# A change to a kernel

A Trainium2 kernel in Tile for eight cores. Each change is traced through the code before it is run; then its result is given, and at the end why.

## The inputs

From the reference program:

~~~python
kernel_name = 'mk_decoder_preln_d1_seqx_r4_f9f6ab'
~~~

The reference program's inputs, by name, type and shape, before any split over the cores:

~~~text
x: bfloat16 [8, 256, 256]
ctx_1024: bfloat16 [8, 256, 256]
L0_attn_Wq: bfloat16 [256, 256]
L0_attn_bq: bfloat16 [256]
L0_attn_Wk: bfloat16 [256, 256]
L0_attn_bk: bfloat16 [256]
L0_attn_Wv: bfloat16 [256, 256]
L0_attn_bv: bfloat16 [256]
L0_attn_Wo: bfloat16 [256, 256]
L0_attn_bo: bfloat16 [256]
L0_xattn_Wq: bfloat16 [256, 256]
L0_xattn_Wk: bfloat16 [256, 256]
L0_xattn_Wv: bfloat16 [256, 256]
L0_xattn_Wfc: bfloat16 [256, 256]
L0_ffn_gamma: bfloat16 [256]
L0_ffn_beta: bfloat16 [256]
L0_ffn_Wg: bfloat16 [8, 256]
L0_ffn_W1: bfloat16 [8, 256, 1024]
L0_ffn_b1: bfloat16 [8, 1024]
L0_ffn_W2: bfloat16 [8, 1024, 256]
L0_ffn_b2: bfloat16 [8, 256]
~~~

## The kernel

This version passes the check below. Lines that stand in the diff are not repeated here, as marked.

~~~python
import numpy as np
import ml_dtypes
from concourse import bass, mybir
F32 = mybir.dt.float32
BF = mybir.dt.bfloat16
I32 = mybir.dt.int32
U32 = mybir.dt.uint32
AF = mybir.ActivationFunctionType
OP = mybir.AluOpType
AX = mybir.AxisListType
ET = mybir.EngineType
P = 128
EPS = 1e-5
W = 256
def input_shard_spec():
    ax = ("core_a", "core_b", "hbm")
    return {"x": (ax, None, None), "ctx_1024": (ax, None, None)}
def kernel(tc, ins, outs):
    nc = tc.nc
# ... lines 20 to 26 stand in the diff
    V, S, G, T, SY = nc.vector, nc.scalar, nc.gpsimd, nc.tensor, nc.sync
    g = lambda n: ins["L0_" + n]
    cb_ = np.zeros((P, 392), np.float32)
    cb_[:, 0:128] = np.eye(128)
    cb_[:, 128:256] = np.kron(np.eye(8), np.ones((16, 16)))
    cb_[:, 256:264] = np.kron(np.eye(8), np.ones((16, 1)))
    cb_[:, 264:392] = np.triu(np.ones((128, 128)), 1)
    cdram = nc.inline_tensor(cb_.astype(ml_dtypes.bfloat16), name="consts_bf")
    iodram = nc.inline_tensor(np.tile(np.arange(1, W + 1), (P, 1)).astype(ml_dtypes.bfloat16), name="consts_io")
    def bank(dt=F32, shape=None):
        return ps.tile(shape or [P, 512], dt, name="bank", tag="bank")
    def ld(eng, name, shape, src, dt=BF):
        t = sb.tile(shape, dt, name=name)
        eng.dma_start(out=t[:], in_=src)
        return t
    nat = lambda ap: ap.rearrange("(t p) d -> p t d", p=P)
    row = lambda ap: ap.rearrange("(o d) -> o d", o=1)
    S.preload_act_table_set("natural_log_exp_and_others")
    with tc.manual_schedule():
        xs = ld(SY, "xs", [P, 2, 256], nat(ins["x"][0, :, :]))
        cst = ld(S, "cst", [P, 392], cdram[:, :])
        ident, ltri = cst[:, 0:128], cst[:, 264:392]
        wk_n = ld(SY, "wk_n", [P, 2, 256], nat(g("attn_Wk")[:, :]))
        wq_n = ld(SY, "wq_n", [P, 2, 256], nat(g("attn_Wq")[:, :]))
        wv_n = ld(SY, "wv_n", [P, 2, 256], nat(g("attn_Wv")[:, :]))
        cx = ld(SY, "cx", [P, 2, 256], nat(ins["ctx_1024"][0, :, :]))
        wo_n = ld(SY, "wo_n", [P, 2, 256], nat(g("attn_Wo")[:, :]))
        wkv = sb.tile([P, 2, 2, 256], BF, name="wkv")
        SY.dma_start(out=wkv[:, :, 0, :], in_=nat(g("xattn_Wk")[:, :]))
# ... lines 56 to 88 stand in the diff
                T.matmul(pw[:], ones[:, 0:P], ones[:], start=True, stop=True)
        def transp(src, ts=(0, 1), pt=None):
            pt = pt or bank(BF, [P, 2, 256])
            for t in ts:
                for k in range(2):
                    T.transpose(pt[:, k, t * P:(t + 1) * P], src[:, t, k * P:(k + 1) * P], ident)
            return pt
        def rsq(dst, src, bias, tag):
            l = rot.tile(list(src.shape), F32, name="l", tag="rsq" + tag)
            S.activation(l[:], src, AF.Ln, bias=bias)
# ... lines 99 to 105 stand in the diff
        sts = []
        for t in range(2):
            st = rot.tile([P, 6], F32, name="st")
            V.bn_stats(st[:], xs[:, t, :])
            sts.append(st)
        for t in range(2):
# ... lines 112 to 117 stand in the diff
        S.copy(wqT[:], pt[:])
        for t in range(2):
            V.tensor_scalar(h[:, t, :], xs[:, t, :], mv[:, t, 0:1], rstd[:, t:t + 1], OP.subtract, OP.mult)
        ph_ = bank(BF, [P, 2, 256])
# ... lines 122 to 141 stand in the diff
        m_ = T2("phi_m", dt=F32)
# ... lines 143 to 323 stand in the diff
        nq = sb.tile([P, 2], F32, name="nq")
        rn = sb.tile([P, 2], F32, name="rn")
# ... lines 326 to 339 stand in the diff
                for k in range(2):
                    T.matmul(pr[:, t, 0:8], cT[:, k, tt], gT[:, j, k, :], start=(j + k == 0), stop=False)
            for j in range(2):
                for k in range(2):
# ... lines 344 to 353 stand in the diff
        for t in range(2):
            S.activation(rn[:, t:t + 1], rn[:, t:t + 1], AF.Exp, scale=-0.5, bias=lb1[:, t:t + 1])
# ... lines 356 to 370 stand in the diff
            V.scalar_tensor_tensor(lg[:, t, :], r0[:, t, :], s2[:, t:t + 1], cbias, OP.mult, OP.add)
        for t in range(2):
# ... lines 373 to 392 stand in the diff
        V.scalar_tensor_tensor(pos[:], pp[:, 0:16].rearrange("p (t e) -> p t e", t=2), 1.0, sel[:], OP.add, OP.mult)
        ci = sb.tile([1, 8], I32, name="ci")
        V.tensor_scalar(ci[0:1, :], pp[0:1, 16:24], 1.0, None, OP.max)
        WHY = "sums of 0/1 selections of this core's 256 tokens"
        engs = {"pe": (T, ET.PE), "act": (S, ET.Activation), "dve": (V, ET.DVE)}
        r1, r2 = {}, {}
        def load_counts(key):
            eng, et = engs[key]
            k1, kw, k2 = eng.to_reg(1), eng.to_reg(W), eng.to_reg(2)
            _, cnt = nc.values_load_multi_w_load_instructions(ci[0:1, :], engines=[et], min_val=1, max_val=256, skip_runtime_bounds_check_because=WHY)
            for e in range(8):
                r1[key, e], r2[key, e] = eng.shape_register(e), eng.shape_register(8 + e)
            u = [(k1, k1)] * 3
            for e in range(0, 8, 2):
                eng.move_shape(
                    [r1[key, e], r2[key, e], r1[key, e + 1], r2[key, e + 1]],
                    [s for c in (cnt[e], cnt[e + 1]) for s in ([(k1, c)] + u, [(k1, c), (kw, k2)] + u[:2])],
                )
        def d1(ap, key, e):
            return ap.shape_from_register(r1[key, e])
        def d2(ap, key, e):
            return ap.shape_from_register(r2[key, e])
        ye = [T2(f"ye{i}", W) for i in range(2)]
        for y in ye:
            G.memset(y[:], 0.0)
        fsel = sb.tile([P, 8, W], BF, name="fsel")
# ... lines 419 to 425 stand in the diff
        def gather_mm(e, pm_):
            px = bank(F32, [P, 2, W])
            for k in range(2):
                for t in range(2):
                    T.matmul(d1(px[:, k, :], "pe", e), z[:, t, k * P:(k + 1) * P], d1(pm_[:, t, :], "pe", e), start=(t == 0), stop=(t == 1))
            return px
        def gather_ev(e, px):
            xg = rot.tile([P, 2, W], BF, name="xg", bufs=2)
            for k in range(2):
                V.tensor_scalar(d1(xg[:, k, :], "dve", e), d1(px[:, k, :], "dve", e), gam[:, k:k + 1], bet[:, k:k + 1], OP.mult, OP.add)
            return xg
# ... lines 437 to 450 stand in the diff
            hh = rot.tile([P, 8, W], BF, name="hh", bufs=2)
            for b in range(4):
                ph = bank(F32, [P, 2, W])
                T.matmul(d2(ph[:], "pe", e), b1t[:, e, :], d2(fsel[:, 2 * b:2 * b + 2, :], "pe", e), start=True, stop=False, skip_group_check=True)
                for j in range(2):
                    f = 2 * b + j
                    for k in range(2):
                        T.matmul(d1(ph[:, j, :], "pe", e), w1[e][:, k, f * P:(f + 1) * P], d1(xg[:, k, :], "pe", e), start=False, stop=(k == 1), skip_group_check=True)
                S.activation(d2(hh[:, 2 * b:2 * b + 2, :], "act", e), d2(ph[:], "act", e), AF.Gelu_apprx_tanh)
            return hh
        def l2(e, hh):
            py = bank(F32, [P, 2, W])
            for d in range(2):
                for f in range(8):
                    T.matmul(d1(py[:, d, :], "pe", e), w2[e][:, f, d * P:(d + 1) * P], d1(hh[:, f, :], "pe", e), start=(f == 0), stop=(f == 7))
            V.tensor_copy(d2(ye[e % 2][:], "dve", e), d2(py[:], "dve", e))
        def back_t(e):
            pt = bank(BF, [P, 2, 256])
# ... lines 469 to 474 stand in the diff
        def back_mm(e, ys, gs_):
# ... lines 476 to 498 stand in the diff
        V.tensor_tensor(gt[:, 1, :], gt[:, 0, :], ex[:, :, 1], OP.mult)
# ... lines 500 to 536 stand in the diff
    every = sb.tile([P, 8, 512], BF, name="every")
    with tc.collective(replica_groups=[list(range(8))], shared_outs=[every[:]], sems=1) as cc:
        (recv,) = cc.sems
        cc.remote_dma_broadcast_einops(every[:], fin[:].rearrange("p t d -> p (t d)"), remote_sem=recv, repeat="R p f -> S p R f")
        cc.wait_inc(recv, 16, acquire=[every[:]])
    for b in range(8):
        SY.dma_start(out=out[b, :, :].rearrange("(t p) d -> p t d", p=P), in_=every[:, b, :].rearrange("p (t d) -> p t d", t=2))
~~~

## The check

Each version is built for the chip and then run in the instruction-level simulator with its race detector on. The run must end, and the outputs must be finite and agree with the reference within bounds. A version can fail by a data race, a semaphore race, a deadlock, NaN or inf, wrong values, a read of memory that it has not written, or a refusal by the build. The simulator fills memory that was never written with NaN and refuses most reads of bytes that still belong to an earlier tile. Tile gives a tile its slot at its first write; tiles of one tag take their slots in the order in which the code first writes them, while other ready work may be reordered; a deadlock over slots is found when the kernel is built. The race detector takes semaphore waits and drains, with what follows from them, as order. Queue order serves between TensorE's matmuls and transposes, except in the row-tile case below; on another engine it does not order a compute instruction's write after an earlier compute instruction's read, whatever the distance. It also counts as data races, when nothing orders them, two engines on one PSUM bank and 32-partition quadrant, reads included; two matmuls from different row tiles of one tiling mode into one bank and quadrant; and two Pool instructions in which different Q7 cores both read or both write the same 16 partitions, the cores being counted from each operand's start partition. A wait on an engine's compute instruction covers its earlier compute instructions. Most reads of SBUF or PSUM bytes last written under another tensor's name are refused, padding included.

## Change 1, to the kernel above

~~~diff
--- before.py
+++ after.py
@@ -20,7 +20,7 @@
     with (
         tc.sbuf_pool(name="sb", bufs=1) as sb,
         tc.sbuf_pool(name="rot", bufs=4) as rot,
-        tc.psum_pool(name="ps", bufs=7) as ps,
+        tc.psum_pool(name="ps", bufs=6) as ps,
     ):
         body(tc, nc, ins, outs[0], sb, rot, ps)
 def body(tc, nc, ins, out, sb, rot, ps):
@@ -56,33 +56,44 @@
         SY.dma_start(out=wkv[:, :, 1, :], in_=nat(g("xattn_Wv")[:, :]))
         qm = sb.tile([P, 2, 2, 256], BF, name="qm")
         SY.dma_start(out=qm[:, :, 0, :], in_=nat(g("xattn_Wq")[:, :]))
-        wfc = ld(SY, "wfc", [P, 2, 256], nat(g("xattn_Wfc")[:, :]))
+        wfc = sb.tile([P, 2, 264], BF, name="wfc")
+        SY.dma_start(out=wfc[:, :, 0:256], in_=nat(g("xattn_Wfc")[:, :]))
         iota = ld(SY, "iota", [P, W], iodram[:, :])
-        brow = sb.tile([1, 4, 256], BF, name="brow")
+        ones = sb.tile([P, 512], BF, name="ones")
+        V.memset(ones[:, 0:256], 1.0)
+        brow = sb.tile([P, 4, 256], BF, name="brow")
+        V.memset(brow[:], 0.0)
+        V.memset(ones[:, 256:512], 1.0)
+        vin = sb.tile([P, 256], BF, name="vin")
+        V.memset(vin[:], 0.0)
+        b2n = sb.tile([P, 256], BF, name="b2n")
+        V.memset(b2n[:], 0.0)
         for i, n in enumerate(["attn_bk", "attn_bq", "attn_bv", "attn_bo"]):
             G.dma_start(out=brow[0:1, i, :], in_=row(g(n)[:]))
-        vin = sb.tile([10, 256], BF, name="vin")
         G.dma_start(out=vin[0:8, :], in_=g("ffn_Wg")[:, :])
         G.dma_start(out=vin[8:9, :], in_=row(g("ffn_gamma")[:]))
         G.dma_start(out=vin[9:10, :], in_=row(g("ffn_beta")[:]))
         b1t = sb.tile([P, 8, P], BF, name="b1t")
         V.memset(b1t[:], 0.0)
         G.dma_start(out=b1t[0:8, :, :], in_=g("ffn_b1")[:, :].rearrange("e (k f) -> k e f", f=P))
-        b2n = sb.tile([8, 256], BF, name="b2n")
-        G.dma_start(out=b2n[:], in_=g("ffn_b2")[:, :])
+        G.dma_start(out=b2n[0:8, :], in_=g("ffn_b2")[:, :])
         w1 = [sb.tile([P, 2, 1024], BF, name=f"w1_{e}") for e in range(8)]
         w2 = [sb.tile([P, 8, 256], BF, name=f"w2_{e}") for e in range(8)]
         for e in range(8):
             SY.dma_start(out=w1[e][:], in_=g("ffn_W1")[e, :, :].rearrange("(k p) f -> p k f", p=P))
             SY.dma_start(out=w2[e][:], in_=g("ffn_W2")[e, :, :].rearrange("(k p) d -> p k d", p=P))
-        ones = sb.tile([P, 512], BF, name="ones")
-        V.memset(ones[:], 1.0)
+        onef = sb.tile([P, P], F32, name="onef")
+        V.memset(onef[:], 1.0)
+        boc = sb.tile([P, 256], BF, name="boc")
+        V.memset(boc[:], 0.0)
+        gate = sb.tile([P, 2, P], BF, name="gate")
+        V.memset(gate[:], 0.0)
         def cb(name, val):
             t = sb.tile([P, 1], F32, name=name)
             V.memset(t[:], float(val))
             return t[:]
         LN16 = float(0.5 * np.log(65536.0))
-        c_eps, c_eps10, c_ln16 = cb("c_eps", EPS), cb("c_eps10", 1e-10 / 1.00001), cb("c_ln16", LN16)
+        c_eps, c_eps10, c_ln16, c_den = cb("c_eps", EPS), cb("c_eps10", 1e-10 / 1.00001), cb("c_ln16", LN16), cb("c_den", 1e-6)
         def warm(n):
             pw = bank()
             for _ in range(n):
@@ -99,7 +110,7 @@
             S.activation(dst, l[:], AF.Exp, scale=-0.5)
         def T2(name, w=256, dt=BF):
             return sb.tile([P, 2, w], dt, name=name)
-        warm(7)
+        warm(6)
         mv = sb.tile([P, 2, 2], F32, name="mv")
         rstd = sb.tile([P, 2], F32, name="rstd")
         h, hT, xc = T2("h"), T2("hT"), T2("xc")
@@ -112,6 +123,7 @@
             V.bn_aggr(mv[:, t, :], sts[t][:])
         rsq(rstd[:], mv[:, :, 1], c_eps, "a")
         wkT, wqT, wvT, woT, wocT = T2("wkT"), T2("wqT"), T2("wvT"), T2("woT"), T2("wocT")
+        wfT, wxqT, cT = T2("wfT"), T2("wxqT"), T2("cT")
         pt = transp(wk_n)
         S.copy(wkT[:], pt[:])
         pt = transp(wq_n)
@@ -122,20 +134,22 @@
         for t in range(2):
             transp(h, (t,), ph_)
             V.tensor_copy(hT[:, :, t * P:(t + 1) * P], ph_[:, :, t * P:(t + 1) * P])
-        for t in range(2):
-            G.tensor_scalar(xc[:, t, :], xs[:, t, :], mv[:, t, 0:1], None, OP.subtract)
         pt = transp(wv_n)
-        V.tensor_copy(wvT[:], pt[:])
+        S.copy(wvT[:], pt[:])
+        pt = transp(cx)
+        S.copy(cT[:], pt[:])
         ks, vs, qT = T2("ks"), T2("vs"), T2("qT")
         pk = [bank() for _ in range(2)]
         pq = bank(F32, [P, 2, 256])
-        o1 = ones[0:1, 0:P]
-        for t in range(2):
-            T.matmul(pk[t][:, 0:256], o1, brow[:, 0, :], start=True, stop=False)
-            for k in range(2):
-                T.matmul(pk[t][:, 0:256], hT[:, k, t * P:(t + 1) * P], wkT[:, k, :], start=False, stop=(k == 1))
-        for m in range(2):
-            T.matmul(pq[:, m, :], brow[:, 1, m * P:(m + 1) * P], ones[0:1, 0:256], start=True, stop=False)
+        o1 = ones[:, 0:P]
+        for j, wT in ((0, wkT), (1, wvT)):
+            for t in range(2):
+                dst = pk[t][:, j * 256:(j + 1) * 256]
+                T.matmul(dst, o1, brow[:, 2 * j, :], start=True, stop=False)
+                for k in range(2):
+                    T.matmul(dst, hT[:, k, t * P:(t + 1) * P], wT[:, k, :], start=False, stop=(k == 1))
+        for m in range(2):
+            T.matmul(pq[:, m, :], brow[:, 1, m * P:(m + 1) * P], ones[:, 0:256], start=True, stop=False)
             for k in range(2):
                 T.matmul(pq[:, m, :], wqT[:, k, m * P:(m + 1) * P], hT[:, k, :], start=False, stop=(k == 1))
         e_ = T2("phi_e", dt=F32)
@@ -143,181 +157,128 @@
         for t in range(2):
             V.tensor_scalar(m_[:, t, :], pk[t][:, 0:256], 0.0, None, OP.min)
             S.activation(e_[:, t, :], m_[:, t, :], AF.Exp)
+        for t in range(2):
+            S.copy(vs[:, t, :], pk[t][:, 256:512])
         eq, rq = T2("eq", dt=F32), T2("rq", dt=F32)
         S.activation(rq[:], pq[:], AF.Relu, scale=-1.0)
         S.activation(eq[:], rq[:], AF.Exp, scale=-1.0)
-        pv = bank(F32, [P, 2, 256])
-        for t in range(2):
-            T.matmul(pv[:, t, :], o1, brow[:, 2, :], start=True, stop=False)
-            for k in range(2):
-                T.matmul(pv[:, t, :], hT[:, k, t * P:(t + 1) * P], wvT[:, k, :], start=False, stop=(k == 1))
         for t in range(2):
             V.scalar_tensor_tensor(ks[:, t, :], pk[t][:, 0:256], 1.0, e_[:, t, :], OP.add, OP.max)
-        V.tensor_copy(vs[:], pv[:])
-        cT = T2("cT")
-        ptc = transp(cx)
-        V.tensor_copy(cT[:], ptc[:])
         pto = transp(wo_n)
-        pwm = bank()
+        small = ps.tile([P, 256], F32, name="small", tag="small", bufs=1)
         for k in range(2):
             for c in range(2):
-                T.matmul(pwm[:, k:k + 1], wo_n[:, c, k * P:(k + 1) * P], ones[:, 0:1], start=(c == 0), stop=(c == 1))
-        kvm = sb.tile([P, 2, 136], BF, name="kvm")
-        pzs = []
-        for m in range(2):
-            pz = bank()
-            for t in range(2):
-                T.matmul(pz[:, 0:128], ks[:, t, m * P:(m + 1) * P], vs[:, t, m * P:(m + 1) * P], start=(t == 0), stop=(t == 1))
-            for t in range(2):
-                T.matmul(pz[:, 128:136], ks[:, t, m * P:(m + 1) * P], ones[:, 0:8], start=(t == 0), stop=(t == 1))
-            pzs.append(pz)
-        V.scalar_tensor_tensor(qT[:], pq[:], 1.0, eq[:], OP.add, OP.max)
-        for m in range(2):
-            V.tensor_tensor(kvm[:, m, :], pzs[m][:, 0:136], cst[:, 128:264], OP.mult)
-        S.copy(woT[:], pto[:])
+                T.matmul(small[:, k:k + 1], wo_n[:, c, k * P:(k + 1) * P], ones[:, 0:1], start=(c == 0), stop=(c == 1))
+        for k in range(2):
+            T.matmul(small[:, 16 + k * 10:26 + k * 10], vin[:, k * P:(k + 1) * P], ident[:, 0:10], start=True, stop=True)
+        pc = [bank() for _ in range(2)]
+        for t in range(2):
+            for k in range(2):
+                T.matmul(pc[t][:], cT[:, k, t * P:(t + 1) * P], wkv[:, k, :, :].rearrange("p a b -> p (a b)"), start=(k == 0), stop=(k == 1))
+        cols = sb.tile([P, 2, 10], F32, name="cols")
+        V.tensor_copy(cols[:], small[:, 16:36].rearrange("p (k e) -> p k e", k=2))
         wom = sb.tile([P, 2], F32, name="wom")
-        S.mul(wom[:], pwm[:, 0:2], 1.0 / 256)
+        V.tensor_scalar(wom[:], small[:, 0:2], 1.0 / 256, None, OP.mult)
+        V.tensor_copy(woT[:], pto[:])
+        gam = sb.tile([P, 2], F32, name="gam")
+        gb = sb.tile([P, 2, 16], F32, name="gb")
+        G.tensor_scalar(gam[:], cols[:, :, 8], float(1.00001 ** -0.5), None, OP.mult)
+        bet = cols[:, :, 9]
+        for k in range(2):
+            G.tensor_scalar(gb[:, k, 0:8], cols[:, k, 0:8], gam[:, k:k + 1], None, OP.mult)
+            G.tensor_scalar(gb[:, k, 8:16], cols[:, k, 0:8], cols[:, k, 9:10], None, OP.mult)
+        for t in range(2):
+            G.tensor_scalar(xc[:, t, :], xs[:, t, :], mv[:, t, 0:1], None, OP.subtract)
+        bom = sb.tile([1, 8], F32, name="bom")
+        V.bn_stats(bom[:, 0:6], brow[0:1, 3, :])
+        V.bn_aggr(bom[:, 6:8], bom[:, 0:6])
+        V.tensor_scalar(boc[0:1, :], brow[0:1, 3, :], bom[:, 6:7], None, OP.subtract)
+        io8 = sb.tile([P, 8], F32, name="io8")
+        V.tensor_scalar(io8[:], iota[:, 0:8], -1.0, None, OP.add)
+        kvm = sb.tile([P, 2, 2, P], BF, name="kvm")
+        pz = bank(F32, [P, 2, 2, P])
+        for m in range(2):
+            for j, r in ((0, vs), (1, None)):
+                for t in range(2):
+                    rhs = ones[:, 0:P] if r is None else r[:, t, m * P:(m + 1) * P]
+                    T.matmul(pz[:, m, j, :], ks[:, t, m * P:(m + 1) * P], rhs, start=(t == 0), stop=(t == 1))
+        mask = cst[:, 128:256].unsqueeze(1).to_broadcast([P, 2, P])
+        for m in range(2):
+            V.tensor_tensor(kvm[:, m, :, :], pz[:, m, :, :], mask, OP.mult)
+        for k in range(2):
+            T.matmul(small[:, 48:64], onef[:], gb[:, k, :], start=(k == 0), stop=(k == 1))
+        ptf = transp(wfc[:, :, 0:256])
+        nk = sb.tile([P, 2], F32, name="nk")
+        rk = sb.tile([P, 2], BF, name="rk")
+        for t in range(2):
+            junk = rot.tile([P, 256], F32, name="junk")
+            S.activation(junk[:], pc[t][:, 0:256], AF.Square, accum_out=nk[:, t:t + 1])
+        for m in range(2):
+            V.scalar_tensor_tensor(qT[:, m, :], pq[:, m, :], 1.0, eq[:, m, :], OP.add, OP.max)
+        gsb = sb.tile([P, 16], F32, name="gsb")
+        V.tensor_copy(gsb[:], small[:, 48:64])
+        cbias = gsb[:, 8:16]
+        V.tensor_scalar(nk[:], nk[:], 1e-24, None, OP.max)
+        oT = T2("oT")
+        ld_, rd = T2("ld_", dt=F32), T2("rd", dt=F32)
+        pns = []
+        for m in range(2):
+            pn = bank(F32, [P, 2, 256])
+            for j in (1, 0):
+                T.matmul(pn[:, j, :], kvm[:, m, j, :], qT[:, m, :], start=True, stop=True)
+            pns.append(pn)
+        for m in range(2):
+            S.activation(ld_[:, m, :], pns[m][:, 1, :], AF.Ln, bias=c_den)
+            S.activation(rd[:, m, :], ld_[:, m, :], AF.Exp, scale=-1.0)
+        S.activation(nk[:], nk[:], AF.Ln, scale=65536.0)
+        S.activation(rk[:], nk[:], AF.Exp, scale=-0.5, bias=c_ln16)
         for k in range(2):
             G.tensor_scalar(wocT[:, k, :], woT[:, k, :], wom[:, k:k + 1], None, OP.subtract)
-        boc = sb.tile([1, 256], BF, name="boc")
-        bom = sb.tile([1, 2], F32, name="bom")
-        junkb = sb.tile([1, 256], F32, name="junkb")
-        S.activation(junkb[:], brow[:, 3, :], AF.Copy, scale=1.0 / 256, accum_out=bom[:, 0:1])
-        G.tensor_scalar(boc[:], brow[:, 3, :], bom[:, 0:1], None, OP.subtract)
-        pc = [bank() for _ in range(2)]
+        gcen = sb.tile([P, 2, 8], F32, name="gcen")
+        gT = sb.tile([P, 2, 2, 8], BF, name="gT")
+        V.tensor_copy(wfT[:], ptf[:])
         for k in range(2):
-            T.matmul(pc[0][:], cT[:, k, 0:P], wkv[:, k, :, :].rearrange("p a b -> p (a b)"), start=(k == 0), stop=(k == 1))
-        o, oT = T2("o"), T2("oT")
-        po_ = bank(BF, [P, 2, 256])
-        pns = []
-        for t in range(2):
-            pn = bank()
-            pnv = pn[:, 0:272].rearrange("p (m c) -> p m c", m=2)
-            for m in range(2):
-                T.matmul(pnv[:, m, :], qT[:, m, t * P:(t + 1) * P], kvm[:, m, :], start=True, stop=True)
-            pns.append(pnv)
-        for k in range(2):
-            T.matmul(pc[1][:], cT[:, k, P:2 * P], wkv[:, k, :, :].rearrange("p a b -> p (a b)"), start=(k == 0), stop=(k == 1))
-        rs = []
-        for t in range(2):
-            r = rot.tile([P, 2, 8], F32, name="rden")
-            V.tensor_scalar(r[:], pns[t][:, :, 128:136], 1e-6, None, OP.add)
-            rs.append(r)
-        r2s = []
-        for t in range(2):
-            r2 = rot.tile([P, 2, 8], F32, name="rden2")
-            V.reciprocal(r2[:], rs[t][:])
-            r2s.append(r2)
-        nk = sb.tile([P, 2], F32, name="nk")
-        rk = sb.tile([P, 2], F32, name="rk")
-        for t in range(2):
-            for m in range(2):
-                V.tensor_tensor(
-                    o[:, t, m * P:(m + 1) * P].rearrange("p (h e) -> p h e", e=16),
-                    pns[t][:, m, 0:128].rearrange("p (h e) -> p h e", e=16),
-                    r2s[t][:, m, :].unsqueeze(2).to_broadcast([P, 8, 16]),
-                    OP.mult,
-                )
-            junk = rot.tile([P, 256], F32, name="junk")
-            S.activation(junk[:], pc[t][:, 0:256], AF.Square, accum_out=nk[:, t:t + 1])
-            transp(o, (t,), po_)
-            V.tensor_copy(oT[:, :, t * P:(t + 1) * P], po_[:, :, t * P:(t + 1) * P])
+            V.scalar_tensor_tensor(gcen[:, k, :], gsb[:, 0:8], -1.0 / 256, gb[:, k, 0:8], OP.mult, OP.add)
+        V.tensor_copy(gT[:, 0, :, :], gcen[:])
+        V.tensor_tensor(gT[:, 1, :, :], gcen[:], gT[:, 0, :, :], OP.subtract)
+        prod = T2("prod")
+        for t in range(2):
+            vv = rot.tile([P, 256], F32, name="vv")
+            V.tensor_tensor(prod[:, t, :], pc[t][:, 0:256], pc[t][:, 256:512], OP.mult)
+        for m in range(2):
+            V.tensor_tensor(oT[:, m, :], pns[m][:, 0, :], rd[:, m, :], OP.mult)
+        for m in range(2):
+            for t in range(2):
+                T.matmul(small[:, 96 + m:97 + m], prod[:, t, m * P:(m + 1) * P], rk[:, t:t + 1], start=(t == 0), stop=(t == 1))
+        for m in range(2):
+            for j in range(2):
+                for k in range(2):
+                    T.matmul(small[:, 64 + m * 8:72 + m * 8], wfT[:, k, m * P:(m + 1) * P], gT[:, j, k, :], start=(j + k == 0), stop=(j + k == 2))
+        ptx = transp(qm[:, :, 0, :])
+        kvc = sb.tile([P, 2], F32, name="kvc")
+        V.tensor_copy(kvc[:], small[:, 96:98])
+        V.tensor_copy(wfc[:, :, 256:264], small[:, 64:80].rearrange("p (m e) -> p m e", m=2))
+        V.tensor_scalar(wxqT[:, 0, :], ptx[:, 0, :], kvc[:, 0:1], None, OP.mult)
+        S.mul(wxqT[:, 1, :], ptx[:, 1, :], kvc[:, 1:2])
         xT, xsq = T2("x1cT"), T2("xsq")
         pxs = []
         for c in range(2):
             px = bank()
             for t in range(2):
                 T.matmul(px[:, t * P:(t + 1) * P], xc[:, t, c * P:(c + 1) * P], ident, start=(t == 0), stop=False, skip_group_check=True)
-            T.matmul(px[:, 0:256], boc[:, c * P:(c + 1) * P], ones[0:1, 0:256], start=False, stop=False, skip_group_check=True)
+            T.matmul(px[:, 0:256], boc[:, c * P:(c + 1) * P], ones[:, 0:256], start=False, stop=False, skip_group_check=True)
             for m in range(2):
                 T.matmul(px[:, 0:256], wocT[:, m, c * P:(c + 1) * P], oT[:, m, :], start=False, stop=(m == 1), skip_group_check=True)
             pxs.append(px)
         V.tensor_copy(xT[:, 0, :], pxs[0][:, 0:256])
         S.copy(xT[:, 1, :], pxs[1][:, 0:256])
-        V.tensor_scalar(nk[:], nk[:], 1e-24, None, OP.max)
-        S.activation(nk[:], nk[:], AF.Ln, scale=65536.0)
-        S.activation(rk[:], nk[:], AF.Exp, scale=-0.5, bias=c_ln16)
-        prod = T2("prod")
-        for t in range(2):
-            vv = rot.tile([P, 256], F32, name="vv")
-            S.copy(vv[:], pc[t][:, 256:512])
-            V.scalar_tensor_tensor(prod[:, t, :], pc[t][:, 0:256], rk[:, t:t + 1], vv[:], OP.mult, OP.mult)
-        pkv = bank()
-        for m in range(2):
-            for t in range(2):
-                T.matmul(pkv[:, m:m + 1], prod[:, t, m * P:(m + 1) * P], ones[:, 0:1], start=(t == 0), stop=(t == 1))
-        kvc = sb.tile([P, 2], F32, name="kvc")
-        V.tensor_copy(kvc[:], pkv[:, 0:2])
-        wfs = sb.tile([P, 2, 264], BF, name="wfs")
-        for m in range(2):
-            V.tensor_scalar(wfs[:, m, 0:256], wfc[:, m, :], kvc[:, m:m + 1], None, OP.mult)
-        pvi = bank()
-        for k in range(2):
-            T.matmul(pvi[:, k * 10:k * 10 + 10], vin[:, k * P:(k + 1) * P], ident[0:10, 0:10], start=True, stop=True)
-        cols = sb.tile([P, 2, 10], F32, name="cols")
-        V.tensor_copy(cols[:], pvi[:, 0:20].rearrange("p (k e) -> p k e", k=2))
-        gam = sb.tile([P, 2], F32, name="gam")
-        V.tensor_scalar(gam[:], cols[:, :, 8], float(1.00001 ** -0.5), None, OP.mult)
-        bet = cols[:, :, 9]
-        gb = sb.tile([P, 2, 16], F32, name="gb")
-        for k in range(2):
-            V.tensor_scalar(gb[:, k, 0:8], cols[:, k, 0:8], gam[:, k:k + 1], None, OP.mult)
-            V.tensor_scalar(gb[:, k, 8:16], cols[:, k, 0:8], cols[:, k, 9:10], None, OP.mult)
-        onef = sb.tile([P, P], F32, name="onef")
-        V.memset(onef[:], 1.0)
-        pgs = bank()
-        for k in range(2):
-            T.matmul(pgs[:, 0:16], onef[:], gb[:, k, :], start=(k == 0), stop=(k == 1))
-        gsb = sb.tile([P, 16], F32, name="gsb")
-        V.tensor_copy(gsb[:], pgs[:, 0:16])
-        cbias = gsb[:, 8:16]
-        gcen = sb.tile([P, 2, 8], F32, name="gcen")
-        gT = sb.tile([P, 2, 2, 8], BF, name="gT")
-        for k in range(2):
-            V.scalar_tensor_tensor(gcen[:, k, :], gsb[:, 0:8], -1.0 / 256, gb[:, k, 0:8], OP.mult, OP.add)
-        V.tensor_copy(gT[:, 0, :, :], gcen[:])
-        V.tensor_tensor(gT[:, 1, :, :], gcen[:], gT[:, 0, :, :], OP.subtract)
-        wfT, wxqT = T2("wfT"), T2("wxqT")
-        pt = transp(wfc)
-        V.tensor_copy(wfT[:], pt[:])
-        pt = transp(qm[:, :, 0, :])
-        S.copy(wxqT[:], pt[:])
-        pfg = bank()
-        for m in range(2):
-            for j in range(2):
-                for k in range(2):
-                    T.matmul(pfg[:, m * 8:m * 8 + 8], wfT[:, k, m * P:(m + 1) * P], gT[:, j, k, :], start=(j + k == 0), stop=(j + k == 2))
-        for m in range(2):
-            V.tensor_scalar(wfs[:, m, 256:264], pfg[:, m * 8:m * 8 + 8], kvc[:, m:m + 1], None, OP.mult)
         mg = sb.tile([P, 2, 8], BF, name="mg")
         for c in range(2):
             pm = bank()
             for m in range(2):
-                T.matmul(pm[:, 0:264], wxqT[:, m, c * P:(c + 1) * P], wfs[:, m, :], start=(m == 0), stop=(m == 1))
+                T.matmul(pm[:, 0:264], wxqT[:, m, c * P:(c + 1) * P], wfc[:, m, :], start=(m == 0), stop=(m == 1))
             S.copy(qm[:, c, 1, :], pm[:, 0:256])
             V.tensor_copy(mg[:, c, :], pm[:, 256:264])
-        for c in range(2):
-            V.tensor_tensor(xsq[:, c, :], xT[:, c, :], xT[:, c, :], OP.mult)
-        pvar = bank()
-        for t in range(2):
-            for c in range(2):
-                T.matmul(pvar[:, t:t + 1], xsq[:, c, t * P:(t + 1) * P], ones[:, 0:1], start=(c == 0), stop=(c == 1))
-        pa = bank(F32, [P, 2, 256])
-        for t in range(2):
-            T.matmul(pa[:, t, :], ident, xs[:, t, :], start=(t == 0), stop=False, skip_group_check=True)
-            T.matmul(pa[:, t, :], ident, cx[:, t, :], start=False, stop=False, skip_group_check=True)
-            T.matmul(pa[:, t, :], o1, brow[:, 3, :], start=False, stop=False, skip_group_check=True)
-            for m in range(2):
-                T.matmul(pa[:, t, :], oT[:, m, t * P:(t + 1) * P], woT[:, m, :], start=False, stop=(m == 1), skip_group_check=True)
-        y1 = T2("y1", dt=F32)
-        S.copy(y1[:], pa[:])
-        ve1 = sb.tile([P, 2], F32, name="ve1")
-        iv1 = sb.tile([P, 2], F32, name="iv1")
-        lb1 = sb.tile([P, 2], F32, name="lb1")
-        V.tensor_scalar(ve1[:], pvar[:, 0:2], 1.0 / 256, EPS, OP.mult, OP.add)
-        V.reciprocal(iv1[:], ve1[:])
-        S.activation(lb1[:], ve1[:], AF.Ln)
-        V.tensor_scalar(lb1[:], lb1[:], -0.5, LN16, OP.mult, OP.add)
         x2 = T2("x2", dt=F32)
         z = T2("z")
         mv2 = sb.tile([P, 2, 2], F32, name="mv2")
@@ -326,14 +287,19 @@
         s2 = sb.tile([P, 2], F32, name="s2")
         lg = T2("lg", 8, F32)
         r0 = T2("r0", 8, F32)
-        prs, pos_ = [], []
+        pos_ = []
         for t in range(2):
             po = bank()
             tt = slice(t * P, (t + 1) * P)
             for c in range(2):
                 T.matmul(po[:], xT[:, c, tt], qm[:, c, :, :].rearrange("p a b -> p (a b)"), start=(c == 0), stop=(c == 1))
             pos_.append(po)
-        pr = bank(F32, [P, 2, 16])
+        for c in range(2):
+            V.tensor_tensor(xsq[:, c, :], xT[:, c, :], xT[:, c, :], OP.mult)
+        for t in range(2):
+            for c in range(2):
+                T.matmul(small[:, 104 + t:105 + t], xsq[:, c, t * P:(t + 1) * P], ones[:, 0:1], start=(c == 0), stop=(c == 1))
+        pr = small[:, 112:144].rearrange("p (t e) -> p t e", t=2)
         for t in range(2):
             tt = slice(t * P, (t + 1) * P)
             for j in range(2):
@@ -344,10 +310,26 @@
                     T.matmul(pr[:, t, 0:8], xT[:, k, tt], gT[:, j, k, :], start=False, stop=(j + k == 2))
             for k in range(2):
                 T.matmul(pr[:, t, 8:16], xT[:, k, tt], mg[:, k, :], start=(k == 0), stop=(k == 1))
+        pa = ps.tile([P, 2, 256], F32, name="pa", tag="acc", bufs=1)
+        for t in range(2):
+            T.matmul(pa[:, t, :], ident, xs[:, t, :], start=(t == 0), stop=False, skip_group_check=True)
+            T.matmul(pa[:, t, :], ident, cx[:, t, :], start=False, stop=False, skip_group_check=True)
+            T.matmul(pa[:, t, :], o1, brow[:, 3, :], start=False, stop=False, skip_group_check=True)
+            for m in range(2):
+                T.matmul(pa[:, t, :], oT[:, m, t * P:(t + 1) * P], woT[:, m, :], start=False, stop=(m == 1), skip_group_check=True)
         for t in range(2):
             junk = rot.tile([P, 256], F32, name="junk")
             S.activation(junk[:], pos_[t][:, 0:256], AF.Square, accum_out=nq[:, t:t + 1])
+        y1 = T2("y1", dt=F32)
+        ve1 = sb.tile([P, 2], F32, name="ve1")
+        iv1 = sb.tile([P, 2], F32, name="iv1")
+        lb1 = sb.tile([P, 2], F32, name="lb1")
+        V.tensor_scalar(ve1[:], small[:, 104:106], 1.0 / 256, EPS, OP.mult, OP.add)
+        V.reciprocal(iv1[:], ve1[:])
+        S.activation(lb1[:], ve1[:], AF.Ln)
         V.tensor_copy(r0[:], pr[:, :, 0:8])
+        V.tensor_copy(y1[:], pa[:])
+        V.tensor_scalar(lb1[:], lb1[:], -0.5, LN16, OP.mult, OP.add)
         V.tensor_tensor(nq[:], nq[:], iv1[:], OP.mult)
         V.tensor_scalar(nq[:], nq[:], 1e-24, None, OP.max)
         S.activation(rn[:], nq[:], AF.Ln, scale=65536.0)
@@ -356,15 +338,17 @@
         sts = []
         for t in range(2):
             V.scalar_tensor_tensor(x2[:, t, :], pos_[t][:, 256:512], rn[:, t:t + 1], y1[:, t, :], OP.mult, OP.add)
-            V.scalar_tensor_tensor(r0[:, t, :], pr[:, t, 8:16], rn[:, t:t + 1], r0[:, t, :], OP.mult, OP.add)
             st = rot.tile([P, 6], F32, name="st")
             V.bn_stats(st[:], x2[:, t, :])
             sts.append(st)
+        warm(8)
         for t in range(2):
             V.bn_aggr(mv2[:, t, :], sts[t][:])
         rsq(s2[:], mv2[:, :, 1], c_eps10, "b")
         s3 = sb.tile([P, 2], F32, name="s3")
         rsq(s3[:], mv2[:, :, 1], c_eps, "c")
+        for t in range(2):
+            V.scalar_tensor_tensor(r0[:, t, :], pr[:, t, 8:16], rn[:, t:t + 1], r0[:, t, :], OP.mult, OP.add)
         mx = T2("mx", 8, F32)
         ix = T2("ix", 8, U32)
         for t in range(2):
@@ -373,20 +357,20 @@
             V.max(mx[:, t, :], lg[:, t, :])
         for t in range(2):
             V.max_index(ix[:, t, :], mx[:, t, :], lg[:, t, :])
-        io8 = sb.tile([P, 8], F32, name="io8")
-        V.tensor_scalar(io8[:], iota[:, 0:8], -1.0, None, OP.add)
         io8b = io8[:].unsqueeze(1).to_broadcast([P, 2, 8])
         oh = sb.tile([P, 2, 2, 8], F32, name="oh")
         for j in range(2):
             V.tensor_tensor(oh[:, j, :, :], io8b, ix[:, :, j:j + 1].to_broadcast([P, 2, 8]), OP.is_equal)
         sel = T2("sel", 8)
         V.tensor_tensor(sel[:], oh[:, 0, :, :], oh[:, 1, :, :], OP.add)
-        pp = bank(F32, [P, 64])
+        pp = small[:, 160:192]
         T.matmul(pp[:, 0:8], ltri, sel[:, 0, :], start=True, stop=True)
         T.matmul(pp[:, 8:16], ltri, sel[:, 1, :], start=True, stop=False)
         T.matmul(pp[:, 8:16], ones[:, 0:P], sel[:, 0, :], start=False, stop=True)
         for t in range(2):
             T.matmul(pp[:, 16:24], ones[:, 0:P], sel[:, t, :], start=(t == 0), stop=(t == 1))
+        nm = sb.tile([P, 2], F32, name="nm")
+        V.tensor_scalar(nm[:], mx[:, :, 0], -1.0, None, OP.mult)
         for t in range(2):
             V.tensor_scalar(z[:, t, :], x2[:, t, :], mv2[:, t, 0:1], s2[:, t:t + 1], OP.subtract, OP.mult)
         pos = T2("pos", 8, F32)
@@ -419,7 +403,7 @@
         G.tensor_copy(fsel[:], ident[:, 0:8].unsqueeze(2).to_broadcast([P, 8, W]))
         acc = ps.tile([P, 2, 256], F32, name="acc", tag="acc", bufs=1)
         def onehot(e):
-            pm_ = rot.tile([P, 2, W], BF, name="pm", bufs=2)
+            pm_ = rot.tile([P, 2, W], BF, name="pm", bufs=3)
             for t in range(2):
                 V.tensor_scalar(pm_[:, t, :], iota[:], pos[:, t, e:e + 1], None, OP.is_equal)
             return pm_
@@ -437,14 +421,14 @@
         def scat_w(e):
             pw = rot.tile([P, 2, W], BF, name="pw", bufs=2)
             for t in range(2):
-                G.tensor_scalar(pw[:, t, :], iota[:], pos[:, t, e:e + 1], gatef[:, t, e:e + 1], OP.is_equal, OP.mult)
+                V.tensor_scalar(pw[:, t, :], iota[:], pos[:, t, e:e + 1], gatef[:, t, e:e + 1], OP.is_equal, OP.mult)
             return pw
         def scat_t(e, pw):
             pt = bank(BF, [P, 2, 2, P])
             for j in range(2):
                 for t in range(2):
                     T.transpose(pt[:, j, t, :], pw[:, t, j * P:(j + 1) * P], ident)
-            gs_ = rot.tile([P, 2, 2, P], BF, name="gs_", bufs=2)
+            gs_ = rot.tile([P, 2, 2, P], BF, name="gs_", bufs=3)
             S.copy(gs_[:], pt[:])
             return gs_
         def l1(e, xg):
@@ -469,6 +453,8 @@
             for j in range(2):
                 for d in range(2):
                     T.transpose(pt[:, j, d * P:(d + 1) * P], ye[e % 2][:, d, j * P:(j + 1) * P], ident)
+            return pt
+        def back_ev(pt):
             ys = rot.tile([P, 2, 256], BF, name="ys", bufs=2)
             V.tensor_copy(ys[:], pt[:])
             return ys
@@ -476,23 +462,24 @@
             for t in range(2):
                 for j in range(2):
                     T.matmul(acc[:, t, :], gs_[:, j, t, :], ys[:, j, :], start=False, stop=(e == 7 and j == 1), skip_group_check=True)
-        pm0 = onehot(0)
-        nm = sb.tile([P, 2], F32, name="nm")
+        pm = [None] * 8
+        pw = [None] * 8
+        pm[0] = onehot(0)
         ex = T2("ex", 8, F32)
         ssum = sb.tile([P, 2], F32, name="ssum")
         dn = sb.tile([P, 2], F32, name="dn")
         gt = sb.tile([P, 2, 2], F32, name="gt")
-        gate = T2("gate", 8)
         gatef = T2("gatef", 8, F32)
-        V.tensor_scalar(nm[:], mx[:, :, 0], -1.0, None, OP.mult)
         for t in range(2):
             S.activation(ex[:, t, :], mx[:, t, :], AF.Exp, bias=nm[:, t:t + 1], accum_out=ssum[:, t:t + 1])
-        for key in engs:
-            load_counts(key)
-        px = gather_mm(0, pm0)
+        load_counts("pe")
+        px = gather_mm(0, pm[0])
+        load_counts("dve")
         xg = gather_ev(0, px)
-        pm1 = onehot(1)
-        px = gather_mm(1, pm1)
+        load_counts("act")
+        pm[1] = onehot(1)
+        px = gather_mm(1, pm[1])
+        xgn = gather_ev(1, px)
         V.scalar_tensor_tensor(dn[:], ssum[:], 1e-9, ex[:, :, 1], OP.mult, OP.add)
         V.tensor_scalar(dn[:], dn[:], 1.0, None, OP.add)
         V.reciprocal(gt[:, 0, :], dn[:])
@@ -500,37 +487,48 @@
         for t in range(2):
             V.tensor_scalar(gatef[:, t, :], oh[:, 0, t, :], gt[:, 0, t:t + 1], None, OP.mult)
             V.scalar_tensor_tensor(gatef[:, t, :], oh[:, 1, t, :], gt[:, 1, t:t + 1], gatef[:, t, :], OP.mult, OP.add)
-        V.tensor_copy(gate[:], gatef[:])
+        pw[0] = scat_w(0)
+        V.tensor_copy(gate[:, :, 0:8], gatef[:])
+        pm[2] = onehot(2)
         res = T2("res", dt=F32)
         a3 = sb.tile([P, 2], F32, name="a3")
         c3 = sb.tile([P, 2], F32, name="c3")
-        V.tensor_scalar(a3[:], s3[:], 1.0, None, OP.add)
-        V.tensor_tensor(c3[:], s3[:], mv2[:, :, 0], OP.mult)
-        pw = scat_w(0)
-        for t in range(2):
-            G.tensor_scalar(res[:, t, :], x2[:, t, :], a3[:, t:t + 1], c3[:, t:t + 1], OP.mult, OP.subtract)
-        prev = None
+        gT2 = sb.tile([P, 2, P], BF, name="gT2")
+        gs_ = [None] * 8
+        ysl = [None] * 8
         for e in range(8):
+            if 1 <= e < 7:
+                px = gather_mm(e + 1, pm[e + 1])
+            if e > 0:
+                pt = back_t(e - 1)
             hh = l1(e, xg)
+            if e > 0:
+                if e < 7:
+                    xgn = gather_ev(e + 1, px)
+                ysl[e - 1] = back_ev(pt)
+            else:
+                for t in range(2):
+                    T.matmul(small[:, t * P:(t + 1) * P], gate[:, t, :], ident, start=True, stop=True)
+                V.tensor_copy(gT2[:], small[:].rearrange("p (t c) -> p t c", t=2))
+                V.tensor_scalar(a3[:], s3[:], 1.0, None, OP.add)
+                V.tensor_tensor(c3[:], s3[:], mv2[:, :, 0], OP.mult)
+                for t in range(2):
+                    G.tensor_scalar(res[:, t, :], x2[:, t, :], a3[:, t:t + 1], c3[:, t:t + 1], OP.mult, OP.subtract)
+            gs_[e] = scat_t(e, pw[e])
             if e == 0:
-                gT2 = sb.tile([8, 2, P], BF, name="gT2")
-                pgt = bank(F32, [8, 2, P])
-                for t in range(2):
-                    T.matmul(pgt[:, t, :], gate[:, t, :], ident, start=True, stop=True)
-                V.tensor_copy(gT2[:], pgt[:])
                 for t in range(2):
                     T.matmul(acc[:, t, :], gT2[:, t, :], b2n[:], start=(t == 0), stop=False, skip_group_check=True)
-            gs_ = scat_t(e, pw)
+            else:
+                back_mm(e - 1, ysl[e - 1], gs_[e - 1])
             if e < 7:
-                xg = gather_ev(e + 1, px)
-                pw = scat_w(e + 1)
-            if e < 6:
-                px = gather_mm(e + 2, onehot(e + 2))
-            if prev is not None:
-                back_mm(*prev)
+                pw[e + 1] = scat_w(e + 1)
+            if 2 <= e + 2 < 8 and pm[e + 2] is None:
+                pm[e + 2] = onehot(e + 2)
             l2(e, hh)
-            prev = (e, back_t(e), gs_)
-        back_mm(*prev)
+            xg = xgn
+        pt = back_t(7)
+        ysl[7] = back_ev(pt)
+        back_mm(7, ysl[7], gs_[7])
         fin = T2("fin")
         for t in range(2):
             V.tensor_tensor(fin[:, t, :], acc[:, t, :], res[:, t, :], OP.add)
~~~

### Trace

1. Hunks in order.
- Pool `ps` goes from 7 to 6 buffers. New tags are `small` (1) and `pa` on the existing tag `acc` (1).
- Setup: `brow`, `vin`, `b2n`, `boc` and `gate` become 128-partition tiles memset to 0. `wfc` becomes [P,2,264]. `ones` is memset in two halves. `onef` moves up and `c_den` is new.
- Projections: `pk[t]` holds K in columns 0:256 and V in 256:512, and `pv` goes.
- Linear attention: `kvm` is [P,2,2,P] and `pn` is produced transposed. The reciprocal becomes Ln then Exp.
- Cross-attention: `rk` becomes BF and moves into a matmul, `prod` is a product of two `pc` halves, and `kvc` scales `wxqT`.
- Tail and router: small matmuls go to slices of `small`, `y1` is copied by V, and `warm(8)` is added.
- Expert loop: `pm` and `gs_` have 3 buffers, `scat_w` moves to V, and `back_t`/`back_ev` are split and delayed by one trip.

2. PSUM space: 6 + 1 `small` + 1 `acc` = 8 banks of 2 KiB, exactly the memory. `pa` is 512 fp32, one bank. `acc` needs that slot again, and `V.tensor_copy(y1[:], pa[:])` is the last use of `pa`. The first write of `acc` comes at e=0, far later, so the slot frees.

3. Can six `bank` slots lock up? At `pz` the candidates are pk0, pk1, pq, pto, pc0, pc1. The `ks` and `vs` reads of `pk` and the `woT` read of `pto` are written earlier and need no `pz`. At `ptx` the live tiles are pc0, pc1, ptf, pn0, pn1 and ptx, which is six. `px0` then needs a slot, and `wfT`, `prod` and `oT` all precede `kvc` on V without waiting for `px0`.
In trip e=3: px(4), pt(2) and four `ph` make six. Each `ph` is freed by its Gelu, and `gather_ev(4)` and `back_ev` free the other two. No cycle appears.

4. Loop indices. At e=0, `xg` is expert 0, `xgn` expert 1, and pm[0..2] are built. e=1 gathers 2 and builds pm[3]; e=5 builds pm[7]; e=6 gathers 7 and sets `xg = xgn`; e=7 gathers none. `back_mm(e-1, ...)` runs at e=1..7, and expert 7 after the loop. `ye[(e - 1) % 2]` is read by `back_t(e-1)` in trip e before `l2(e+1)` overwrites it. The rotations of 3 `pm`, 3 `gs_`, 2 `pw` and 2 `ys` cover these distances.

5. Does `small` mix accumulation groups? A start clears the bank's written bits without clearing data, as the Trainium skill says in its PSUM page. In printed order each group in `small` closes before the next opens: 0:2, 16:36, 48:64, 96:98, 64:80, 104:106, then `pr`, then `pp`. The middle `pr` lines left out are not judged. At e=0 the gate matmuls overwrite 0:256, after `pos` and `ci` have read `pp`; Tile orders that write behind those reads. `gT2` then reads 256 columns, all just written.

6. New rows. Are partitions 1..127 of `brow`, `vin`, `b2n`, `boc` written before K=128 matmuls? Each has a full `V.memset(..., 0.0)` before the partial DMA or V write. `gate` is memset, then columns 0:8 are written. Zero rows add nothing, and full K leaves no row-tile pairs.

7. Linear attention algebra. With j=1, `ones` as the moving operand gives the key sum in all 128 columns; the mask keeps the same head. `pn[:, 1, :]` is then each feature's denominator and `pn[:, 0, :]` its numerator, both [feature, token]. Ln with bias 1e-6 and Exp with scale -1 give the reciprocal. `oT` reads one PSUM operand and SBUF `rd`, which is legal. V and S both read each `pn` bank, but V's read depends on `rd`, which follows S's Ln.

8. Cross-attention scale. `rk` per token now enters as the moving operand, so `small[:, 96+m]` is sum over tokens of prod·rk. `kvc` scales partitions of `wxqT`, which are the contraction index m, so it reaches `qm` and `mg` equally. The algebra holds provided `prod` is K·V.

9. Operands of that product. The old code ran `S.copy(vv[:], pc[t][:, 256:512])` and multiplied PSUM K by SBUF `vv`. The new code is `V.tensor_tensor(prod[:, t, :], pc[t][:, 0:256], pc[t][:, 256:512], OP.mult)`. `vv` is still allocated but never written or read. `pc` comes from `bank()`, the PSUM pool, so both tensor inputs are PSUM. The Trainium skill's PSUM page states that a VectorE instruction may take at most one tensor input from PSUM; given two, trn2 reads the second as zeros and reports no error. Neither exception there (pointer scalars, match pairs) applies.

10. Consequence for t=0 and t=1: `prod` = K·0 = 0. Then `small[:, 96:98]` = 0, `kvc` = 0, and `wxqT` = 0. `pm` is 0, so `qm[:, c, 1, :]` and `mg` are 0. `pos_[t][:, 256:512]` is then 0, `x2` collapses to `y1`, and the router loses its `pr[:, t, 8:16]` term. `nq` comes from columns 0:256 and stays positive, so nothing becomes NaN. The output is finite but lacks the cross-attention term from `pos_[t][:, 256:512]`, and routing can flip.

11. Remaining places. `bom` has statistics in 0:6 and mean in 6, both written before use. `gb`, `gam` and `xc` on Pool use SBUF only. `scat_w` on V reads `pos` and `gatef`, both V-written earlier. `wfc` 256:264 is written before `pm` reads all 264. `S.mul` takes a [P,1] scale, which ScalarE allows. V and S share the `ptx` and `pc` banks, and Tile serializes same-bank pairs within a tensor. The SBUF growth is a few KiB.

12. Weighing: slots, loop order, zero rows and group order all close. The one fault is certain on every schedule: two PSUM tensor inputs in `prod`. A build check could refuse it first, but the skill reports no error and a zero operand. The forecast is therefore finite wrong values, with a refusal by the build as the second possibility.

Verdict before the run: it gives wrong values (chance of passing: 13 in 100).

### Result

The version was refused by the build.

~~~text
AssertionError: tensor_tensor: in0 and in1 cannot both be in PSUM; an instruction reads at most one non-scalar input from PSUM (copy one to SBUF first)
~~~

## Trying a fix

Step 9 found it: `in0` and `in1` of the refused `tensor_tensor` are `pc[t][:, 0:256]` and `pc[t][:, 256:512]`, written into `prod`. The idle `vv` must carry the second half in SBUF; no other printed Vector line pairs two PSUM tensors.

~~~diff
--- before.py
+++ after.py
@@ -245,5 +245,6 @@
         for t in range(2):
             vv = rot.tile([P, 256], F32, name="vv")
-            V.tensor_tensor(prod[:, t, :], pc[t][:, 0:256], pc[t][:, 256:512], OP.mult)
+            S.copy(vv[:], pc[t][:, 256:512])
+            V.tensor_tensor(prod[:, t, :], pc[t][:, 0:256], vv[:], OP.mult)
         for m in range(2):
             V.tensor_tensor(oT[:, m, :], pns[m][:, 0, :], rd[:, m, :], OP.mult)
~~~

The product now has one PSUM input and one SBUF input, and `rk` still enters only in the matmul. `vv` has four buffers for two uses. The copy follows the `rk` activation on ScalarE and needs no later slot, so `pc` is still released before `px` needs it. The refusal came while the kernel was being built, so a later build refusal, a slot deadlock or a race may still be hidden in the large change. Chance of passing: 80 in 100.

The patched version passed the check.

The run confirms the fix under the check: the build accepts the product and the whole version passes; the patched version was not run on a chip. The patch cures the fault. It gives up part of the change, the product without a ScalarE copy: each product on `V` now waits for its `S.copy`. The rest of the change stays, with `rk` still applied in the matmul.

## Why change 1 failed

The deciding rule is that a VectorE instruction may take at most one tensor input from PSUM. The message enforces it when the kernel is built, and the Trainium skill's PSUM page gives the same limit.

Before the change, `S.copy(vv[:], pc[t][:, 256:512])` put V in SBUF, and `scalar_tensor_tensor` read one PSUM tensor, `vv` and the scalar `rk[:, t:t + 1]`. Moving `rk` into the later matmul did not remove the need for that copy.

On a chip. The build refuses this version, so no program exists and nothing reaches a chip.

The trace in hindsight. Steps 9 and 10 found the right line and the right rule, but the outcome drawn from them was wrong. The statement in step 9 about zeros and no error describes trn2 running such an instruction; this version is stopped earlier, by an assertion of the build.

What was assumed without checking is that the instruction would be built. Step 12 named a refusal by the build, yet ranked it second. The check's own text lists "a refusal by the build" among the failures, and operand placement is visible at build time: `pc` plainly comes from `ps`. A refusal is met before any value exists, so it should have ranked first. The zero-propagation chain in step 10 was not run.

Three smaller statements were also false, without bearing on the result. Step 3 counted `pc0`, `pc1` and `ptf` as live at `ptx`, but in TensorE's queue the matmuls that read `prod`, `rk` and `wfT` come before the transposes into `ptx`, so the last reads of those three tiles are already done. Step 5 said that middle `pr` lines are left out, but the kernel listing and the diff together print all of them, and each `pr` group closes before the next opens. Step 1 said that `gate` becomes a 128-partition tile, but `T2("gate", 8)` already had 128 partitions; the change widens its rows and adds the memset.

To carry over. For every new or changed VectorE instruction, above all where a PSUM-to-SBUF copy disappears, check which memory each tensor input lives in; pointer scalars do not count. If two inputs of such a `tensor_tensor` are in PSUM, forecast a build refusal before wrong values.
